# A change to a kernel

A Trainium2 kernel in raw Bass. Each change is traced through the code before it is run; then its result is given, and at the end why.

## The inputs

From the reference program:

~~~python
kernel_name = 'mk_flamingo_gated_d2_seqx_r8_ba0e2f'
~~~

The reference program's inputs, by name, type and shape:

~~~text
x: float32 [8, 56, 128]
ctx_1024: float32 [8, 1500, 128]
g_xattn: float32 [2]
g_ffn: float32 [2]
L0_ffn_w_q: float32 [128, 1024]
L0_ffn_keys: float32 [8, 32, 2, 64]
L0_ffn_w_down: float32 [8192, 128]
L0_ffn_w_up: float32 [8192, 128]
L1_xattn_Wq: float32 [128, 128]
L1_xattn_bq: float32 [128]
L1_xattn_Wk: float32 [128, 128]
L1_xattn_bk: float32 [128]
L1_xattn_Wv: float32 [128, 128]
L1_xattn_bv: float32 [128]
L1_xattn_Wo: float32 [128, 128]
L1_xattn_bo: float32 [128]
L1_ffn_W_router: float32 [128, 8]
L1_ffn_b_router: float32 [8]
L1_ffn_W1: float32 [8, 128, 512]
L1_ffn_b1: float32 [8, 512]
L1_ffn_W2: float32 [8, 512, 128]
L1_ffn_b2: float32 [8, 128]
~~~

## The kernel

This version passes the check below. Parts that the changes do not touch are left out, as marked.

~~~python
from contextlib import ExitStack
import concourse.bass as bass
from concourse import mybir
ALU = mybir.AluOpType
ACT = mybir.ActivationFunctionType
AX_X = mybir.AxisListType.X
F32 = mybir.dt.float32
BF16 = mybir.dt.bfloat16
F16 = mybir.dt.float16
I32 = mybir.dt.int32
U32 = mybir.dt.uint32
P = 128
# ... lines 13 to 16 left out
def build_gated_layers(nc, x_T, ctx_T, ctx_nat, g_xattn, g_ffn, weights, fold_w, w_tab, W1, W2, out):
    NB, NJ, D = out.shape
    NI = ctx_T.shape[1] // NB
    TOK = NB * NJ
    LB = P // NB
    C = 100
    NS = NI // C
    assert NS * C == NI and NS < LB and D == P
    BS = LB * (NJ + NS - 2)
    assert NI <= 2048
    STEPS = NJ + NS - 1
    PADJ = NS - 1
    JW = NJ + PADJ
    SLOT = C + 1
# ... lines 31 to 33 left out
    PIECE = 500
    NPIECE = NI // PIECE
# ... lines 36 to 40 left out
    TB = 5
# ... lines 42 to 44 left out
    STORES = 8
    DT_STEPS = PIECE // C
    NHK, NK = 8, 32
    FOLD = fold_w.shape[1] // 3 * 2
    NH = 16
    DH = D // NH
    HQ = NH * NJ
    NCH = -(-NI // P)
    VT, VTW = NH // 2, 2 * DH + 1
    VW = VT * VTW
    UNITS = NH // 2 * NPIECE
    PRODUCTS = ((0, 0), (1, 0), (2, 0), (0, 2), (0, 1), (1, 1))
    NPR = len(PRODUCTS) * 2 * DH
    KPIECE = 375
    KPB = NI // KPIECE
    NKP = NB * KPB
# ... lines 61 to 67 left out
    assert all(DUE[b * NCH + MAXROW_AT - 1] >= (b + 1) * UNITS for b in range(NB - 1))
    NE, F = W1.shape[0], W1.shape[2]
    FC = F // P
    TT = TOK // 4
# ... lines 72 to 78 stand in the diff
    FIRST_HOP_GROUP, LOOSE = 3, 4
    item = lambda n: n + (n >= 2)
    NITEMS = VG + 1
# ... lines 82 to 86 left out
    with ExitStack() as ctx:
        def sb(name, shape, dt=F32):
            return ctx.enter_context(nc.sbuf_tensor(name, shape, dt))
        def sem(name):
            return ctx.enter_context(nc.semaphore(name))
        banks = ctx.enter_context(nc.psum_tensor("banks", [P, 8, 512], F32))
        ps = [banks[:, i, :] for i in range(8)]
        ctxT = sb("ctxT", [P, NB * NI])
        N_DIST, N_NAT, N_JUMP, N_R = NB * BS + P, 4 * NS * D, NJ * C, (STEPS + 1) * SLOT
        arena = sb("arena", [P, N_DIST + N_NAT + N_JUMP + N_R])
# ... lines 97 to 100 left out
        N_B = TB * C
        NVALS = NCH * NB * VW + 32
# ... lines 103 to 112 left out
        o_fold = NVALS + 6 * HQ
# ... lines 114 to 118 left out
        R = arena[:, o_R:]
# ... lines 120 to 129 left out
        def later(rows, n, dt=F32):
# ... lines 131 to 145 left out
        ident = sb("ident", [P, P])
# ... lines 147 to 152 left out
        Wk_sb, cols = weight(D), weight(3)
        Wq_sb, Wv_sb = weight(D), weight(D)
        WoAB = weight(2 * D).rearrange("p (a d) -> p a d", a=2)
# ... lines 156 to 161 stand in the diff
        blk = sb("blk", [P, P])
        first = sb("first", [P, NB])
# ... lines 164 to 170 left out
        rowc2 = sb("rowc2", [C, NS])
        rowc21 = sb("rowc21", [C, NS])
# ... lines 173 to 175 left out
        ZW = STEPS + 1
        zt = mring[:, 0:NB * ZW].rearrange("p (b j) -> p b j", b=NB)
        hit_at = mring[:, NB * ZW:NB * ZW + 2 * SLOT]
# ... lines 179 to 186 stand in the diff
        Am = work[0:C, o_am:o_am + A_RING * 2 * NJ].rearrange("c (a n) -> c a n", a=A_RING)
        g4 = sb("g4", [P, 4])
        gt = sb("gt", [P, 4])
        x_tok = sb("x_tok", [TT, 4, D])
        xT = sb("xT", [P, TOK])
# ... lines 192 to 194 left out
        xnT = sb("xnT", [P, TOK])
# ... lines 196 to 211 left out
        gath = arena[0:TT, o_kp:o_kp + 4 * NHK * 2 * D].rearrange("p (t h d) -> p t h d", t=4, h=NHK)
# ... lines 213 to 215 left out
        KPW = NH // 2 * NI // 2
        kp_words = [ctxT[:, 0:KPW], ctxT[:, KPW:2 * KPW], arena[:, o_kp:o_kp + KPW]]
        KP = [w.bitcast(BF16).rearrange("p (m i) -> p m i", m=NH // 2) for w in kp_words]
        assert o_kp + 4 * NHK * 2 * D <= o_R + N_R and KPW <= 4 * NHK * 2 * D
        QP = arena[:, o_att + 2 * HQ:o_att + 6 * HQ].bitcast(BF16).rearrange(
            "p (m b n) -> p m b n", m=NH // 2, b=NB)
# ... lines 222 to 224 left out
        QS = later(P, 3 * 2 * TOK, BF16).rearrange("p (x n) -> p x n", x=3)
# ... lines 226 to 230 left out
        both = arena[:, o_att + 6 * HQ:o_att + 6 * HQ + 8 * NJ]
        assert o_att + 6 * HQ + 8 * NJ <= N_DIST + N_NAT + N_JUMP + N_R
        o_pick = o_att + 6 * HQ + 8 * NJ
        picks = arena[:, o_pick:o_pick + NH // 2 * 3 * NPR // 2].bitcast(BF16).rearrange(
            "p (m x n) -> p m x n", m=NH // 2, x=3)
# ... lines 236 to 238 left out
        OAB = QS.rearrange("p x n -> p (x n)").bitcast(F32)[:, 0:2 * TOK].rearrange("p (a n) -> p a n", a=2)
# ... lines 240 to 295 left out
        s_ex = sem("rows_summed")
        s_u = sem("sums_copied")
        s_uT = sem("sums_transposed")
# ... lines 299 to 301 left out
        s_tabs = sem("attention_tables_step")
# ... lines 303 to 306 left out
        s_kd = [sem(f"key_parts_stored{r}") for r in range(STORES)]
        s_kpl = [[sem(f"key_parts_loaded{r}_{half}") for half in range(2)] for r in range(3)]
        s_am = sem("path_starts_ready")
        s_pm = sem("path_masks_ready")
        s_qs = sem("queries_split")
# ... lines 312 to 318 stand in the diff
        s_xnk = sem("tokens_transposed")
        s_xnc = sem("tokens_copied")
        s_sim = sem("similarities_ready")
        s_picked = sem("similarities_used")
        s_idx = sem("experts_chosen")
# ... lines 324 to 327 left out
        s_up = sem("expert_rows_scaled")
        s_oT = sem("memory_output_transposed")
# ... lines 330 to 332 left out
        s_vp = sem("values_projected")
        s_vc = sem("values_copied")
        s_kp = sem("keys_projected")
        s_q = sem("queries_projected")
        s_q4 = sem("queries_of_heads_ready")
# ... lines 338 to 367 left out
        def piece(a, u):
            n, g = u // PAIRS, u % PAIRS
            return a.rearrange("p (b i) -> p b i", b=NB)[:, 2 * g:2 * g + 2, n * PIECE:(n + 1) * PIECE]
        def rises_of(k):
            o = N_B - C if k == NCODES - 1 else 0
            return rises[:, o:o + CODES[k][1] * C]
        def left_of(k):
            return left_last[:, :] if k == NCODES - 1 else left[k % 2][:, 0:CODES[k][1] * C]
        R_slot = lambda k, n, lo, cnt: view(R[:, :], [[SLOT, n], [1, cnt]], k * SLOT + lo)
        score_bank = lambda k: 3 + k % 3 if k < UNITS else k % 2
        score_ring = lambda k: 3 if k < UNITS else 2
        block = ctx.enter_context(nc.Block())
        @block.sync
        def _(sp):
            sp.dma_start(xT[:, :], x_T[:, :]).then_inc(s_x, 16)
# ... lines 383 to 388 stand in the diff
                sp.dma_start(key_parts[n // KPB, :, :, i:i + KPIECE].rearrange("x p i -> p x i"),
                             kq[n % STORES]).then_inc(s_kd[n % STORES], 16)
            for n in range(NKP):
                store_keys(n)
                if n == 4:
                    sp.wait_ge(s_turn, UN)
# ... lines 395 to 405 left out
            def load_key_parts(b):
                for c, (kx, _) in enumerate(PRODUCTS):
                    if b < 2 and c >= 2:
                        sp.wait_ge(s_kpl[b][c % 2], 16 * (c // 2))
                    sp.dma_start(KP[b % 3][c:NPR:len(PRODUCTS), :, :],
                                 key_parts[b, kx].rearrange("(m r) i -> r m i", r=2 * DH)
                                 ).then_inc(s_kpl[b % 3][c % 2], 16)
# ... lines 413 to 423 stand in the diff
            sp.wait_ge(s_s2, NCH * (NB - NB % 3))
            sp.dma_start(W1s, W1.rearrange("e d f -> d e f")).then_inc(s_w12, 16)
            sp.dma_start(W2s, W2.rearrange("e (c p) d -> p (e c) d", p=P)).then_inc(s_w12, 16)
            sp.wait_ge(s_fc, 1)
            sp.dma_start(out.rearrange("b j d -> (b j) d").rearrange("(t p) d -> p t d", t=4),
                         x_tok[:, :, :]).then_inc(s_out, 16)
            sp.wait_ge(s_out, 16)
        @block.gpsimd
        def _(pool):
            n = 0
            def done(ins):
# ... lines 435 to 440 stand in the diff
            done(nc.gpsimd.memset(blk[:, :], 1.0))
            done(nc.gpsimd.iota(twice[:, :], [[1, 2 * SLOT]], base=-int(OFF), channel_multiplier=0,
                                allow_small_or_imprecise_dtypes=True))
            done(nc.gpsimd.iota(rowc2[:, :], [[2 * SLOT, NS]], base=2 - int(OFF), channel_multiplier=2,
# ... lines 445 to 457 left out
            s_t = s_tabs
            done2 = lambda ins: ins.then_inc(s_t, 1)
# ... lines 460 to 471 left out
            for r in range(STORES):
                pool.wait_ge(s_kd[r], 16 * len(range(r, NKP, STORES)))
# ... lines 474 to 476 left out
            pool.wait_ge(s_eb, 1)
# ... lines 478 to 488 stand in the diff
            done2(nc.gpsimd.affine_select(out=identb, in_=identb, compare_op=ALU.not_equal, fill=1.0, base=0,
                                          pattern=[[-1, P]], channel_multiplier=1))
            pool.wait_ge(s_vp, item(2))
            nc.gpsimd.memset(picks, 0.0).then_inc(s_picks, 1)
            pool.wait_ge(s_picks, 1)
            own = ident[:, :].rearrange("p (m r) -> p m r", r=G)
            for c, (_, qx) in enumerate(PRODUCTS):
                nc.gpsimd.tensor_copy(picks[:, :, qx, c::len(PRODUCTS)], own).then_inc(s_picks, 1)
            for t in range(4):
                pool.wait_ge(s_idx, t + 1)
                for h in range(NHK):
                    c = t * NHK + h
# ... lines 501 to 518 stand in the diff
            for part in range(3):
# ... lines 520 to 526 stand in the diff
                steps += 1
# ... lines 528 to 547 left out
        def _(act):
# ... lines 549 to 594 left out
            def values_copied(n):
                b, i = n // (NCH // 4), n % (NCH // 4)
                if 4 * n == split:
                    act.wait_ge(s_vz, 5)
                act.wait_ge(s_vp, item(n) + 1)
                tail = NI - (NCH - 1) * P if i == NCH // 4 - 1 else P
                for r, c0, c1 in ((P, 0, 4),) if tail == P else ((P, 0, 3), (tail, 3, 4)):
                    dst = vals[0:r, (b * NCH + 4 * i + c0) * VW:(b * NCH + 4 * i + c1) * VW].rearrange(
                        "p (c g w) -> p c g w", g=VT, w=VTW)
                    last = nc.scalar.activation(
                        dst[:, :, :, 0:2 * DH],
                        ps[item(n) % 2][0:r, c0 * D:c1 * D].rearrange("p (c g w) -> p c g w", g=VT, w=2 * DH),
                        ACT.Copy)
                last.then_inc(s_vc, 1)
# ... lines 609 to 636 left out
            for n in range(NKP, NKP + 2):
                key_step(n)
            act.wait_ge(s_small, 32)
            nc.scalar.activation(gt[:, :], g4[:, :], ACT.Tanh).then_inc(s_gate, 1)
# ... lines 641 to 653 stand in the diff
                for par in range(2):
                    nc.scalar.activation(U[64 * par:64 * par + NJ, g, :], ps[SUM_BANK[g]][64 * par:64 * par + NJ, 0:D],
                                         ACT.Copy).then_inc(s_u, 1)
            def deviation(k):
                lo, hi = LN_COLS[k]
                act.wait_ge(s_var, k + 2)
                nc.scalar.activation(rstd[:, lo:hi], ps[LN_BANK[k]][:, lo:hi], ACT.Sqrt, bias=epsc[:, 0:1]
# ... lines 661 to 667 stand in the diff
            def up(t):
                act.wait_ge(s_coef, t + 1)
                for h in range(NHK):
                    nc.scalar.activation(gath[:, t, h, D:], gath[:, t, h, D:], ACT.Copy, scale=hcol[:, t, h:h + 1]
                                         ).then_inc(s_up, 1)
            def queries(t):
                lo, hi = TILE_COLS[t]
                act.wait_ge(s_q, t + 1)
                q4 = Qm.rearrange("p (b a q) -> p b a q", b=NB, a=2)
                for a in range(2):
                    last = nc.scalar.activation(q4[:, 2 * t:2 * t + 2, a, :],
                                                ps[0][:, lo:hi].rearrange("p (b q) -> p b q", q=NJ), ACT.Identity,
                                                bias=bqh[:, a:a + 1], scale=hm[:, a:a + 1])
                last.then_inc(s_q4, 1)
            def query_rows(t):
                for p in range(NH // 4):
# ... lines 684 to 713 stand in the diff
            def head_sums(b):
# ... lines 715 to 724 left out
            for b in range(NB):
                for c in range(NCH):
# ... lines 727 to 729 left out
                    rows = min(P, NI - c * P)
# ... lines 731 to 733 left out
                    nc.scalar.activation(
                        Pt[0:rows, g % 2, :].rearrange("p (a n) -> p a n", a=2),
                        banks[0:rows, 2 + 2 * (g % 2):4 + 2 * (g % 2), 0:HQ // 2], ACT.Exp,
                        scale=float(DH) ** -0.5).then_inc(s_exp, 1)
# ... lines 738 to 772 left out
        def _(ve):
# ... lines 774 to 810 left out
            def centre(k):
                lo, hi = LN_COLS[k]
                ve.wait_ge(s_mean, k + 2)
                link(nc.vector.tensor_tensor(xc[:, lo:hi], xT[:, lo:hi], ps[LN_BANK[k]][:, lo:hi], ALU.subtract))
                nc.vector.tensor_tensor(xsq[:, lo:hi], xc[:, lo:hi], xc[:, lo:hi], ALU.mult).then_inc(s_cen, 1)
            def scale(k):
                lo, hi = LN_COLS[k]
                ve.wait_ge(s_std, k + 2)
                link(nc.vector.reciprocal(rstd[:, lo:hi], rstd[:, lo:hi]))
                nc.vector.tensor_tensor(xnT[:, lo:hi], xc[:, lo:hi], rstd[:, lo:hi], ALU.mult).then_inc(s_xn, 1)
# ... lines 821 to 842 left out
            def d2_of(u):
# ... lines 844 to 847 left out
                nc.vector.tensor_scalar(sd[:, u % D_RING, :], ps[4 + u % 2][:, 0:PIECE], bbc[:, g:g + 1], 0.0,
                                        ALU.add, ALU.max).then_inc(s_d2, 1)
# ... lines 850 to 872 stand in the diff
                    ve.wait_ge(s_sim, t + 1)
                    sims = ps[7][0:TT, :].rearrange("p (g k) -> p g k", k=NK)
                    eq = prod[0:TT, 0:2 * NHK * NK]
# ... lines 876 to 889 left out
                def down(t):
                    ve.wait_ge(s_xnc, t + 1)
                    ve.wait_ge(s_gath[t], 16 * NHK)
                    link(nc.vector.tensor_tensor(pr, gath[:, t, :, 0:D], x_tok[:, t, :].unsqueeze(1).broadcast_to(
                        [TT, NHK, D]), ALU.mult))
                def dots(t):
                    nc.vector.tensor_reduce(hcol[:, t, :], pr, AX_X, ALU.add).then_inc(s_hcol, 1)
                    ve.wait_ge(s_hcol, t + 1)
                def coefficients(t):
                    ve.wait_ge(s_gelu, t + 1)
                    nc.vector.tensor_tensor(hcol[:, t, :], hcol[:, t, :], score[:, t, :], ALU.mult).then_inc(s_coef, 1)
                def add_memory(t):
                    lo, hi = TILE_COLS[t]
                    ve.wait_ge(s_oT, t + 1)
                    nc.vector.scalar_tensor_tensor(out=xT[:, lo:hi], in0=ps[0][:, lo:hi], scalar=gt[:, 2:3],
                                                   in1=xT[:, lo:hi], op0=ALU.mult, op1=ALU.add).then_inc(s_xr, 1)
                    ve.wait_ge(s_xr, 5 + t)
                def split_queries(t):
                    ve.wait_ge(s_q4, t + 1)
                    lo, hi = 4 * NJ * t, 4 * NJ * (t + 1)
                    q, parts = Qm[:, lo:hi], QS[:, :, lo:hi]
                    link(nc.vector.tensor_copy(parts[:, 0, :], q))
# ... lines 912 to 972 stand in the diff
                nc.vector.tensor_reduce(mx3[:, b % 2, u // NPIECE, u % NPIECE:u % NPIECE + 1],
                                        ps[score_bank(k)][0:2 * NJ, 0:PIECE], AX_X, ALU.max).then_inc(s_mx, 1)
            def attention_layer():
                def split_maxima(b, step):
                    if step == 0:
                        ve.wait_ge(s_mx, UNITS * (b + 1))
# ... lines 979 to 1052 left out
            def expert_layer():
# ... lines 1054 to 1083 left out
                for e in range(NE):
# ... lines 1085 to 1087 left out
                    ins = nc.vector.scalar_tensor_tensor(
# ... lines 1089 to 1178 left out
        def _(pe):
            def mean_of(k):
                lo, hi = LN_COLS[k]
                nc.tensor.matmul(ps[LN_BANK[k]][:, lo:hi], meanw[:, :], xT[:, lo:hi], start=True, stop=True
                                 ).then_inc(s_mean, 1)
            def variance_of(k):
                lo, hi = LN_COLS[k]
                pe.wait_ge(s_cen, k + 3)
                nc.tensor.matmul(ps[LN_BANK[k]][:, lo:hi], meanw[:, :], xsq[:, lo:hi], start=True, stop=True
                                 ).then_inc(s_var, 1)
            def dots(u):
                n, g = u // PAIRS, u % PAIRS
                pe.wait_ge(s_ctx[u], 16)
                if u < 2:
                    pe.wait_ge(s_xm, u + 1)
                else:
                    pe.wait_ge(s_d2, u - 1)
                for h in range(2):
                    nc.tensor.matmul(ps[4 + u % 2][h * J64:(h + 1) * J64, 0:PIECE], xm2[:, 2 * g + h, :],
                                     piece(ctxT, u)[:, h, :], start=True, stop=False, skip_group_check=True)
                pe.wait_ge(s_sq, u + 1)
                for h in range(2):
                    last = nc.tensor.matmul(ps[4 + u % 2][h * J64:(h + 1) * J64, 0:PIECE], ones[:, 0:J64],
                                            sqT[:, u % SQ_RING, h, :], start=False, stop=True,
                                            skip_group_check=True)
                last.then_inc(s_dot, 1)
# ... lines 1205 to 1320 left out
            for half in range(2):
                last = nc.tensor.matmul(ps[4 + half][0:C, 0:NB // 2 * ZW], ones[:, 0:C],
                                        zt[:, half * NB // 2:(half + 1) * NB // 2, :].rearrange("p b j -> p (b j)"),
                                        start=True, stop=True)
            last.then_inc(s_eb, 1)
            def sums(g, slabs):
                for s in slabs:
                    if s == 0:
                        pe.wait_ge(s_nat2[2 * g], 16)
# ... lines 1330 to 1349 stand in the diff
                if t == 0:
                    pe.wait_ge(s_vc, 3)
                else:
                    pe.wait_ge(s_idx, t)
# ... lines 1354 to 1376 stand in the diff
                    pe.wait_ge(s_vc, NITEMS)
                for h in range(NHK):
                    pe.wait_ge(s_up, t * NHK + h + 1)
                    last = nc.tensor.matmul(ps[0][:, lo:hi], gath[:, t, h, D:], ident[0:TT, 0:TT],
                                            start=(h == 0), stop=(h == NHK - 1))
                last.then_inc(s_oT, 1)
            def queries(t):
                lo, hi = TILE_COLS[t]
                pe.wait_ge(s_xn, 5 + t)
                nc.tensor.matmul(ps[0][:, lo:hi], Wq_sb, xnT[:, lo:hi], start=True, stop=True).then_inc(s_q, 1)
            def query_rows(t):
# ... lines 1388 to 1403 stand in the diff
                for half in range(2):
                    last = nc.tensor.matmul(ps[1][:, lo:hi], WoAB[:, half, :], OAB[:, half, lo:hi],
                                            start=(half == 0), stop=(half == 1))
                last.then_inc(s_wo, 1)
            def row_scores(b, u):
                k = b * UNITS + u
                if u == 0:
                    for half in range(2):
# ... lines 1412 to 1424 stand in the diff
                if b >= 2:
                    pe.wait_ge(s_ob, b - 1)
                for pair in range(NH // 2):
                    last = nc.tensor.transpose(maxrows[b % 2][:, pair, :], npart[:, pair, :],
                                               identb[0:2 * NJ, 0:2 * NJ])
                last.then_inc(s_nmt, 1)
            def weigh_values(g):
                b, c = g // NCH, g % NCH
                rows = min(P, NI - c * P)
# ... lines 1434 to 1436 left out
                for t in range(VT):
                    q, o = 32 * (t % 4), (t // 4) * 2 * NJ
                    v0 = (g * VT + t) * VTW
                    last = nc.tensor.matmul(ps[6 + b % 2][q:q + 32, o:o + 2 * NJ], vals[0:rows, v0:v0 + 32],
                                            Pt[0:rows, g % 2, 2 * t * NJ:2 * (t + 1) * NJ],
# ... lines 1442 to 1477 stand in the diff
                    if g >= 2:
                        pe.wait_ge(s_exp, g - 1)
                    units = [(1 + k // UNITS, k % UNITS) for k in range(DUE[g - 1] if g else 0, DUE[g])]
                    for m in range(NH // 2):
                        if m % 4 == 0 and len(units) > 1:
                            row_scores(*units.pop(0))
# ... lines 1484 to 1491 stand in the diff
                    if g >= 1:
# ... lines 1493 to 1562 left out
def laid_weights(inputs, np):
# ... lines 1564 to 1569 left out
    NE = v("ffn_b2").shape[0]
# ... lines 1571 to 1604 left out
~~~

## The check

Each version is built for the chip and then run in the instruction-level simulator with its race detector on. The run must end, and the outputs must be finite and agree with the reference within bounds. A version can fail by a data race, a semaphore race, a deadlock, NaN or inf, wrong values, a read of memory that it has not written, or a refusal by the build. The simulator fills memory that was never written with NaN and refuses most reads of bytes that still belong to an earlier tile.

## Change 1, to the kernel above

~~~diff
--- before.py
+++ after.py
@@ -72,7 +72,8 @@
     CUT = 3 * TT
     TILE_COLS = tuple((t * TT, (t + 1) * TT) for t in range(4))
     LN_COLS = ((0, TOK),) + 2 * TILE_COLS + ((0, CUT), (CUT, TOK))
-    LN_BANK = (0,) + 4 * (6,) + 4 * (0,) + (0, 3)
+    LN_BANK = (0, 6, 3, 2, 6) + 4 * (0,) + (0, 3)
+    QR_BANK = (1, 2, 6, 7)
     ATT = 9
     VG = NCH // 4 * NB
     VALUES_IN = {NTB - 2: range(2), NTB - 1: range(2, 3)}
@@ -156,6 +157,10 @@
         bvAB, Wr, b1s, b2s, brB = weight(2), weight(W1.shape[0]), weight(NE * F // P), weight(NE), weight(NE)[0:TT, :]
         assert at == weights.shape[1]
         key_parts = nc.dram_tensor("key_parts", (NB, 3, P, NI), BF16, kind="Internal").ap()
+        ones_row = nc.dram_tensor("ones_row", (NH // 2, NI), BF16, kind="Internal").ap()
+        ONE_P = 16
+        ones_src = arena[0:ONE_P, N_DIST:N_DIST + NH // 2 * NI // 2 // ONE_P]
+        assert NH // 2 * NI // 2 // ONE_P <= N_B
         G = 2 * DH
         meanw = sb("meanw", [P, P])
         ones = sb("ones", [P, P])
@@ -179,8 +184,13 @@
         EB = work[0:C, 6 * N_B:6 * N_B + NB * ZW].rearrange("c (b j) -> c b j", b=NB)
         assert NB * ZW + 2 * SLOT <= 2 * N_B and NB * ZW <= 2 * N_B
         o_pm = o_kp + 3 * NW - o_R
-        assert o_pm + 2 * NS * 2 * NJ <= N_R
-        Pm = R[0:C, o_pm:o_pm + 2 * NS * 2 * NJ].rearrange("c (r s n) -> c r s n", r=2, s=NS)
+        Pm = R[0:C, o_pm:o_pm + NS * 2 * NJ].rearrange("c (s n) -> c s n", s=NS)
+        A3_RING = 5
+        o_a3 = o_pm + NS * 2 * NJ
+        assert o_a3 + A3_RING * 6 * NJ <= N_R
+        Am3 = R[0:C, o_a3:o_a3 + A3_RING * 6 * NJ].rearrange("c (r n) -> c r n", r=A3_RING)
+        Pm3 = arena[0:C, NVALS:NVALS + NS * 6 * NJ].rearrange("c (s n) -> c s n", s=NS)
+        assert NVALS + NS * 6 * NJ <= o_fold
         U = work[:, 8 * N_B:8 * N_B + NB // 2 * D].rearrange("p (t d) -> p t d", d=D)
         o_am = 8 * N_B + NB // 2 * D
         A_RING = 8
@@ -312,7 +322,9 @@
         s_ql = sem("query_parts_laid")
         s_qpa = sem("query_parts_copied_by_act")
         s_picks = sem("row_picks_ready")
-        s_one = sem("ones_rows_ready")
+        s_ones = sem("ones_filled")
+        s_oned = sem("ones_stored")
+        s_one = [sem(f"ones_rows_loaded{r}") for r in range(3)]
         s_wqT = sem("memory_query_weights_loaded")
         s_vz = sem("value_tiles_filled")
         s_xr = sem("hidden_state_updated")
@@ -383,6 +395,9 @@
             for u in range(UN):
                 sp.dma_start(piece(ctxT, u), piece(ctx_T, u)).then_inc(s_ctx[u], 16)
             sp.dma_start(wts[:, :], weights[:, :]).then_inc(s_w, 16)
+            sp.wait_ge(s_ones, 1)
+            sp.dma_start(ones_row.rearrange("m i -> (m i)").rearrange("(p w) -> p w", p=ONE_P), ones_src.bitcast(BF16)
+                         ).then_inc(s_oned, 16)
             def store_keys(n):
                 sp.wait_ge(s_kx[2], n + 1)
                 i = n % KPB * KPIECE
@@ -413,11 +428,18 @@
             for r in range(STORES):
                 sp.wait_ge(s_kd[r], 16 * len(range(r, NKP, STORES)))
             sp.wait_ge(s_ex, NB // 2)
+            def load_ones(r):
+                sp.dma_start(KP[r][NPR:NPR + 3, :, :], ones_row.unsqueeze(0).broadcast_to([3, NH // 2, NI])
+                             ).then_inc(s_one[r], 16)
+            sp.wait_ge(s_oned, 16)
             load_key_parts(0)
+            load_ones(0)
             sp.wait_ge(s_vp, NITEMS)
             load_key_parts(1)
+            load_ones(1)
             sp.wait_ge(s_oT, 4)
             load_key_parts(2)
+            load_ones(2)
             for b in range(3, NB):
                 sp.wait_ge(s_s2, NCH * (b - 2))
                 load_key_parts(b)
@@ -435,6 +457,8 @@
                 nonlocal n
                 n += 1
                 ins.then_inc(s_pool, 1)
+            nc.gpsimd.memset(ones_src, 1.0 + 0x3F80 / 2.0 ** 23).then_inc(s_ones, 1)
+            pool.wait_ge(s_ones, 1)
             done(nc.gpsimd.memset(ident[:, :], 0.0))
             done(nc.gpsimd.iota(pidx[:, :], [[1, 1]], base=0, channel_multiplier=1))
             done(nc.gpsimd.memset(first[:, :], 0.0))
@@ -478,11 +502,9 @@
             done2(nc.gpsimd.iota(kiota, [[0, 2 * NHK], [1, NK]], base=-NK, channel_multiplier=0,
                                  allow_small_or_imprecise_dtypes=True))
             pool.wait_ge(s_t, 5)
-            done2(nc.gpsimd.memset(QP[NPR:P, :, :, :], 0.0))
-            pool.wait_ge(s_t, 6)
             done2(nc.gpsimd.memset(sel, 0.0))
             done2(nc.gpsimd.memset(identb, 0.0))
-            pool.wait_ge(s_t, 8)
+            pool.wait_ge(s_t, 7)
             selv = sel.rearrange("p (t m) -> p t m", m=32)
             done2(nc.gpsimd.affine_select(out=selv, in_=selv, compare_op=ALU.not_equal, fill=1.0, base=-2 * DH,
                                           pattern=[[-32, 4], [0, 32]], channel_multiplier=1))
@@ -501,18 +523,9 @@
                     nc.gpsimd.indirect_dma_start(
                         out=gath[:, t, h, :], out_offset=None, in_=w_tab[:, :],
                         in_offset=bass.IndirectOffsetOnAxis(ap=idx[:, c:c + 1], axis=0)).then_inc(s_gath[t], 16)
-            pool.wait_ge(s_t, 10)
-            pool.wait_ge(s_ex, NB // 2)
+            pool.wait_ge(s_t, 9)
+            pool.wait_ge(s_oT, 4)
             pool.wait_ge(s_picks, 1 + len(PRODUCTS))
-            for r in range(3):
-                if r == 2:
-                    pool.wait_ge(s_oT, 4)
-                if r:
-                    pool.wait_ge(s_one, r)
-                if r == 1:
-                    pool.wait_ge(s_vp, NITEMS)
-                nc.gpsimd.memset(kp_words[r][NPR:P, :], 1.0 + 0x3F80 / 2.0 ** 23).then_inc(s_one, 1)
-            pool.wait_ge(s_one, 3)
             nc.gpsimd.iota(eiota[:, :, :], [[0, 4], [1, NE]], base=-NE, channel_multiplier=0,
                            allow_small_or_imprecise_dtypes=True).then_inc(s_et, 1)
             nc.gpsimd.memset(sele, 0.0).then_inc(s_et, 1)
@@ -520,7 +533,7 @@
                 pool.wait_ge(s_et, 2 + part)
                 nc.gpsimd.affine_select(out=sele, in_=sele, compare_op=ALU.not_equal, fill=1.0, base=-part * NE,
                                         pattern=[[-1, NE], [0, P]], channel_multiplier=1).then_inc(s_et, 1)
-            pool.wait_ge(s_t, 10)
+            pool.wait_ge(s_t, 9)
             steps = 0
             def step(ins):
                 nonlocal steps
@@ -641,13 +654,19 @@
             nc.scalar.activation(warm[:, :], epsc[:, :], ACT.Sqrt)
             for n in range(FIRST_HOP_GROUP, VG - LOOSE):
                 values_copied(n)
-            def path_starts(g, slabs):
+            def path_starts(slabs):
                 for s in slabs:
-                    i = g * NS + s
-                    if i >= A_RING:
-                        act.wait_ge(s_pm, i - A_RING + 1)
-                    nc.scalar.activation(Am[:, i % A_RING, :].rearrange("c (b j) -> c b j", j=NJ),
-                                         EB[:, 2 * g:2 * g + 2, s:s + NJ], ACT.Relu, scale=-1.0,
+                    if s >= A_RING:
+                        act.wait_ge(s_pm, s - A_RING + 1)
+                    nc.scalar.activation(Am[:, s % A_RING, :].rearrange("c (b j) -> c b j", j=NJ),
+                                         EB[:, 0:2, s:s + NJ], ACT.Relu, scale=-1.0,
+                                         bias=rowc21[:, s:s + 1]).then_inc(s_am, 1)
+            def other_starts(slabs):
+                for s in slabs:
+                    if s >= A3_RING:
+                        act.wait_ge(s_pm, NS + s - A3_RING + 1)
+                    nc.scalar.activation(Am3[:, s % A3_RING, :].rearrange("c (b j) -> c b j", j=NJ),
+                                         EB[:, 2:NB, s:s + NJ], ACT.Relu, scale=-1.0,
                                          bias=rowc21[:, s:s + 1]).then_inc(s_am, 1)
             def path_sums(g):
                 act.wait_ge(s_ex, g + 1)
@@ -661,7 +680,7 @@
                                      ).then_inc(s_std, 1)
             def tokens_copied(t):
                 act.wait_ge(s_xnk, t + 1)
-                nc.scalar.activation(x_tok[:, t, :], ps[6][0:TT, 0:D], ACT.Copy).then_inc(s_xnc, 1)
+                nc.scalar.activation(x_tok[:, t, :], ps[LN_BANK[1 + t]][0:TT, 0:D], ACT.Copy).then_inc(s_xnc, 1)
             def gelu(t):
                 act.wait_ge(s_hcol, t + 1)
                 nc.scalar.activation(hcol[:, t, :], hcol[:, t, :], ACT.Gelu).then_inc(s_gelu, 1)
@@ -684,30 +703,48 @@
                     act.wait_ge(s_ql, t * NH // 4 + p + 1)
                     nc.scalar.activation(
                         QP[0:NPR, 2 * p:2 * p + 2, 2 * t:2 * t + 2, :],
-                        ps[1 + p % 2][0:NPR, 0:8 * NJ].rearrange("p (m b n) -> p m b n", m=2, b=2), ACT.Copy
+                        ps[QR_BANK[p]][0:NPR, 0:8 * NJ].rearrange("p (m b n) -> p m b n", m=2, b=2), ACT.Copy
                         ).then_inc(s_qpa, 1)
             act.wait_ge(s_ebc, 2)
-            path_starts(0, range(NS))
-            for t in range(4):
-                if t < 3:
-                    path_starts(t + 1, range(A_RING))
-                path_sums(t)
-                deviation(1 + t)
-                if t < 3:
-                    path_starts(t + 1, range(A_RING, NS))
-                else:
-                    gelu(0)
-                    up(0)
-                tokens_copied(t)
-                values_copied(VG - LOOSE + t)
-            for t in range(4):
-                if t < 3:
-                    gelu(t + 1)
-                deviation(5 + t)
-                if t < 3:
-                    up(t + 1)
-                queries(t)
-                query_rows(t)
+            path_starts(range(NS))
+            other_starts(range(A3_RING))
+            path_sums(0)
+            deviation(1)
+            other_starts(range(A3_RING, NS))
+            tokens_copied(0)
+            path_sums(1)
+            path_sums(2)
+            deviation(2)
+            tokens_copied(1)
+            path_sums(3)
+            deviation(3)
+            tokens_copied(2)
+            values_copied(VG - LOOSE)
+            deviation(4)
+            gelu(0)
+            values_copied(VG - LOOSE + 1)
+            tokens_copied(3)
+            up(0)
+            values_copied(VG - LOOSE + 2)
+            values_copied(VG - LOOSE + 3)
+            deviation(5)
+            gelu(1)
+            up(1)
+            queries(0)
+            query_rows(0)
+            gelu(2)
+            deviation(6)
+            up(2)
+            queries(1)
+            query_rows(1)
+            deviation(7)
+            queries(2)
+            query_rows(2)
+            gelu(3)
+            up(3)
+            deviation(8)
+            queries(3)
+            query_rows(3)
             def maxima_rows(b):
                 act.wait_ge(s_nmt, b + 1)
                 nc.scalar.activation(QP[NPR:NPR + 3, :, b, :], maxrows[b % 2], ACT.Copy).then_inc(s_nmc, 1)
@@ -850,23 +887,28 @@
             for u in range(PAIRS + 2):
                 d2_of(u)
             def memory_layer():
-                def masks(g, slabs):
+                def masks(slabs):
                     for s in slabs:
-                        i = g * NS + s
-                        if s == 0 and g >= 2:
-                            ve.wait_ge(s_ex, g - 1)
-                        ve.wait_ge(s_am, i + 1)
+                        ve.wait_ge(s_am, s + 1)
                         nc.vector.scalar_tensor_tensor(
-                            out=Pm[:, g % 2, s, :].rearrange("c (b j) -> c b j", j=NJ),
-                            in0=EB[:, 2 * g:2 * g + 2, s + 1:s + 1 + NJ], scalar=rowc2[:, s:s + 1],
-                            in1=Am[:, i % A_RING, :].rearrange("c (b j) -> c b j", j=NJ), op0=ALU.is_ge, op1=ALU.min
+                            out=Pm[:, s, :].rearrange("c (b j) -> c b j", j=NJ),
+                            in0=EB[:, 0:2, s + 1:s + 1 + NJ], scalar=rowc2[:, s:s + 1],
+                            in1=Am[:, s % A_RING, :].rearrange("c (b j) -> c b j", j=NJ), op0=ALU.is_ge, op1=ALU.min
+                            ).then_inc(s_pm, 1)
+                def other_masks(slabs):
+                    for s in slabs:
+                        ve.wait_ge(s_am, NS + s + 1)
+                        nc.vector.scalar_tensor_tensor(
+                            out=Pm3[:, s, :].rearrange("c (b j) -> c b j", j=NJ),
+                            in0=EB[:, 2:NB, s + 1:s + 1 + NJ], scalar=rowc2[:, s:s + 1],
+                            in1=Am3[:, s % A3_RING, :].rearrange("c (b j) -> c b j", j=NJ), op0=ALU.is_ge, op1=ALU.min
                             ).then_inc(s_pm, 1)
                 def add_alignment(t):
                     ve.wait_ge(s_uT, t + 1)
                     lo, hi = TILE_COLS[t]
                     x3 = xT[:, lo:hi].rearrange("p (a j) -> p a j", j=NJ)
                     nc.vector.scalar_tensor_tensor(
-                        out=x3, in0=ps[6][:, t * P:(t + 1) * P].rearrange("p (a j) -> p a j", a=2)[:, :, 0:NJ],
+                        out=x3, in0=ps[LN_BANK[1 + t]][:, 0:P].rearrange("p (a j) -> p a j", a=2)[:, :, 0:NJ],
                         scalar=gt[:, 0:1], in1=x3, op0=ALU.mult, op1=ALU.add).then_inc(s_xr, 1)
                     ve.wait_ge(s_xr, t + 1)
                 def choose(t):
@@ -912,61 +954,74 @@
                     link(nc.vector.tensor_tensor(q, q, parts[:, 0, :], ALU.subtract))
                     link(nc.vector.tensor_copy(parts[:, 1, :], q))
                     nc.vector.tensor_tensor(parts[:, 2, :], q, parts[:, 1, :], ALU.subtract).then_inc(s_qs, 1)
-                masks(0, range(NS))
-                for t in range(4):
-                    add_alignment(t)
-                    if t < 3:
-                        masks(t + 1, range(4))
-                    else:
-                        down(0)
-                    centre(1 + t)
-                    if t < 3:
-                        masks(t + 1, range(4, A_RING))
-                    else:
-                        dots(0)
-                    scale(1 + t)
-                    if t < 3:
-                        masks(t + 1, range(A_RING, NS))
-                    else:
-                        coefficients(0)
-                    if t == 0:
-                        ve.wait_ge(s_tabs, 5)
-                    choose(t)
-                for t in range(2):
-                    down(t + 1)
-                    add_memory(t)
-                    dots(t + 1)
-                    centre(5 + t)
-                    coefficients(t + 1)
-                    scale(5 + t)
-                    split_queries(t)
-                for u in range(3):
-                    reduce_scores(0, u)
+                beside = iter(range(UNITS))
+                def some_maxima(count):
+                    for _ in range(count):
+                        reduce_scores(0, next(beside))
+                masks(range(NS))
+                for r in range(STORES):
+                    ve.wait_ge(s_kd[r], 16 * len(range(r, NKP, STORES)))
+                add_alignment(0)
+                other_masks(range(3))
+                centre(1)
+                other_masks(range(3, A3_RING))
+                scale(1)
+                other_masks(range(A3_RING, NS))
+                ve.wait_ge(s_tabs, 5)
+                choose(0)
+                add_alignment(1)
+                centre(2)
+                add_alignment(2)
+                scale(2)
+                centre(3)
+                choose(1)
+                scale(3)
+                add_alignment(3)
+                down(0)
+                centre(4)
+                dots(0)
+                choose(2)
+                scale(4)
+                coefficients(0)
+                choose(3)
+                add_memory(0)
+                down(1)
+                centre(5)
+                dots(1)
+                scale(5)
+                coefficients(1)
+                split_queries(0)
+                add_memory(1)
+                down(2)
+                centre(6)
+                dots(2)
+                some_maxima(1)
+                scale(6)
+                coefficients(2)
+                some_maxima(2)
+                split_queries(1)
+                some_maxima(2)
+                add_memory(2)
+                some_maxima(1)
+                centre(7)
+                some_maxima(2)
+                scale(7)
+                some_maxima(2)
+                split_queries(2)
                 down(3)
-                add_memory(2)
-                reduce_scores(0, 3)
+                some_maxima(1)
                 dots(3)
-                centre(7)
-                reduce_scores(0, 4)
+                some_maxima(1)
                 coefficients(3)
-                reduce_scores(0, 5)
-                scale(7)
-                reduce_scores(0, 6)
-                reduce_scores(0, 7)
-                split_queries(2)
-                reduce_scores(0, 8)
-                reduce_scores(0, 9)
+                some_maxima(4)
                 add_memory(3)
-                reduce_scores(0, 10)
+                some_maxima(1)
                 centre(8)
-                for u in (11, 12):
-                    reduce_scores(0, u)
+                some_maxima(2)
                 scale(8)
-                for u in (13, 14, 15):
-                    reduce_scores(0, u)
+                some_maxima(2)
                 split_queries(3)
-                for u in range(16, UNITS):
-                    reduce_scores(0, u)
+                some_maxima(3)
             def reduce_scores(b, u):
                 k = b * UNITS + u
                 ve.wait_ge(s_s1, k + 1)
@@ -1330,20 +1385,21 @@
                         pe.wait_ge(s_nat2[2 * g + 1], 16)
                         if g >= 2:
                             pe.wait_ge(s_u, 2 * (g - 1))
-                    pe.wait_ge(s_pm, NS * g + s + 1)
+                    pe.wait_ge(s_pm, NS * min(g, 1) + s + 1)
                     for par in range(2):
                         b = 2 * g + par
                         last = nc.tensor.matmul(ps[SUM_BANK[g]][64 * par:64 * par + NJ, 0:D],
-                                                Pm[:, g % 2, s, par * NJ:(par + 1) * NJ],
+                                                (Pm3[:, s, (b - 2) * NJ:(b - 1) * NJ] if g else
+                                                 Pm[:, s, par * NJ:(par + 1) * NJ]),
                                                 nat[b][:, s * D:(s + 1) * D],
                                                 start=(s == 0), stop=(s == NS - 1), skip_group_check=True)
                 if slabs[-1] == NS - 1:
                     last.then_inc(s_ex, 1)
             def sums_transposed(t):
                 pe.wait_ge(s_u, 2 * (t + 1))
-                if t >= 1:
-                    pe.wait_ge(s_xnc, t)
-                nc.tensor.transpose(ps[6][:, t * P:(t + 1) * P], U[:, t, :], ident[:, :]).then_inc(s_uT, 1)
+                if t == 3:
+                    pe.wait_ge(s_xnc, 1)
+                nc.tensor.transpose(ps[LN_BANK[1 + t]][:, 0:P], U[:, t, :], ident[:, :]).then_inc(s_uT, 1)
             def similarities(t):
                 lo, hi = TILE_COLS[t]
                 pe.wait_ge(s_xn, 1 + t)
@@ -1354,23 +1410,45 @@
                 nc.tensor.matmul(ps[7][0:TT, :], xnT[:, lo:hi], fold[:, :], start=True, stop=True).then_inc(s_sim, 1)
             def tokens(t):
                 lo, hi = TILE_COLS[t]
-                nc.tensor.transpose(ps[6][0:TT, 0:D], xnT[:, lo:hi], ident[:, :]).then_inc(s_xnk, 1)
-            sums(0, range(NS))
-            for t in range(4):
-                sums_transposed(t)
+                nc.tensor.transpose(ps[LN_BANK[1 + t]][0:TT, 0:D], xnT[:, lo:hi], ident[:, :]).then_inc(s_xnk, 1)
+            def mean_of_tile(t):
                 pe.wait_ge(s_xr, t + 1)
                 mean_of(1 + t)
-                if t < 3:
-                    sums(t + 1, range(4))
-                variance_of(1 + t)
-                if t < 3:
-                    sums(t + 1, range(4, A_RING))
-                similarities(t)
-                tokens(t)
-                if t < 3:
-                    sums(t + 1, range(A_RING, NS))
+            def loose_values(t):
                 for i in range(4 * (VG - LOOSE + t), 4 * (VG - LOOSE + t + 1)):
                     value(i)
+            sums(0, range(NS))
+            sums_transposed(0)
+            mean_of_tile(0)
+            sums(1, range(3))
+            variance_of(1)
+            sums(1, range(3, A3_RING))
+            similarities(0)
+            tokens(0)
+            sums(1, range(A3_RING, NS))
+            sums(2, range(8))
+            sums_transposed(1)
+            mean_of_tile(1)
+            sums(2, range(8, NS))
+            variance_of(2)
+            sums_transposed(2)
+            sums(3, range(8))
+            mean_of_tile(2)
+            similarities(1)
+            tokens(1)
+            sums(3, range(8, NS))
+            variance_of(3)
+            sums_transposed(3)
+            similarities(2)
+            mean_of_tile(3)
+            tokens(2)
+            loose_values(0)
+            variance_of(4)
+            loose_values(1)
+            similarities(3)
+            tokens(3)
+            loose_values(2)
+            loose_values(3)
             def heads_summed(t):
                 lo, hi = TILE_COLS[t]
                 if t == 0:
@@ -1388,16 +1466,20 @@
                 pe.wait_ge(s_qs, t + 1)
                 if t == 0:
                     pe.wait_ge(s_picks, 1 + len(PRODUCTS))
+                    pe.wait_ge(s_xnc, 4)
+                    pe.wait_ge(s_idx, 4)
+                else:
+                    pe.wait_ge(s_qpa, t * NH // 4)
                 cols0 = 4 * NJ * t
-                for p in range(NH // 4):
-                    if t or p >= 2:
-                        pe.wait_ge(s_qpa, t * NH // 4 + p - 1)
-                    for m in (2 * p, 2 * p + 1):
-                        for x in range(3):
-                            last = nc.tensor.matmul(ps[1 + p % 2][0:NPR, m % 2 * 4 * NJ:(m % 2 + 1) * 4 * NJ],
-                                                    picks[:, m, x, :], QS[:, x, cols0:cols0 + 4 * NJ],
+                for m2 in range(2):
+                    for x in range(3):
+                        for p in range(NH // 4):
+                            last = nc.tensor.matmul(ps[QR_BANK[p]][0:NPR, m2 * 4 * NJ:(m2 + 1) * 4 * NJ],
+                                                    picks[2 * G * p:2 * G * (p + 1), 2 * p + m2, x, :],
+                                                    QS[2 * G * p:2 * G * (p + 1), x, cols0:cols0 + 4 * NJ],
                                                     start=(x == 0), stop=(x == 2))
-                    last.then_inc(s_ql, 1)
+                            if m2 == 1 and x == 2:
+                                last.then_inc(s_ql, 1)
             def project_output(part):
                 lo, hi = LN_COLS[ATT + part]
                 pe.wait_ge(s_ob, hi // NJ)
@@ -1412,13 +1494,10 @@
                         pe.wait_ge(s_kpl[b % 3][half], 16 * len(PRODUCTS) // 2 * (b // 3 + 1))
                     if b == 0:
                         pe.wait_ge(s_qpa, NH // 4)
-                    elif b < 3:
-                        pe.wait_ge(s_one, b + 1)
                 if k % UNITS >= score_ring(k) or k > UNITS:
                     pe.wait_ge(s_mx, k - score_ring(k) + 1)
-                rows = NPR if b == 0 else P
-                nc.tensor.matmul(ps[score_bank(k)][0:2 * NJ, 0:PIECE], QP[0:rows, u // NPIECE, b, :],
-                                 KP[b % 3][0:rows, u // NPIECE, (u % NPIECE) * PIECE:(u % NPIECE + 1) * PIECE],
+                nc.tensor.matmul(ps[score_bank(k)][0:2 * NJ, 0:PIECE], QP[0:NPR, u // NPIECE, b, :],
+                                 KP[b % 3][0:NPR, u // NPIECE, (u % NPIECE) * PIECE:(u % NPIECE + 1) * PIECE],
                                  start=True, stop=True).then_inc(s_s1, 1)
             def maxima_to_rows(b):
                 pe.wait_ge(s_np, b + 1)
@@ -1442,36 +1521,53 @@
                                             start=(c == 0 and t < 4), stop=(c == NCH - 1),
                                             skip_group_check=True)
                 last.then_inc(s_pv, 1)
-            for t in range(2):
-                heads_summed(t)
-                pe.wait_ge(s_xr, 5 + t)
-                mean_of(5 + t)
-                variance_of(5 + t)
-                queries(t)
-                query_rows(t)
             beside = iter(range(UNITS))
             def some_scores(count):
                 for _ in range(count):
                     row_scores(0, next(beside))
-            some_scores(3)
-            for t in range(2, 4):
-                heads_summed(t)
-                some_scores(1)
+            def mean_of_memory(t):
                 pe.wait_ge(s_xr, 5 + t)
                 mean_of(5 + t)
-                some_scores(1 if t == 2 else 2)
-                variance_of(5 + t)
-                some_scores(2)
-                queries(t)
-                some_scores(2)
-                query_rows(t)
-                some_scores(1 if t == 2 else UNITS - 17)
+            heads_summed(0)
+            mean_of_memory(0)
+            variance_of(5)
+            queries(0)
+            heads_summed(1)
+            query_rows(0)
+            mean_of_memory(1)
+            some_scores(2)
+            variance_of(6)
+            some_scores(1)
+            queries(1)
+            some_scores(2)
+            heads_summed(2)
+            query_rows(1)
+            some_scores(1)
+            mean_of_memory(2)
+            some_scores(2)
+            variance_of(7)
+            some_scores(1)
+            queries(2)
+            some_scores(1)
+            query_rows(2)
+            some_scores(6)
+            heads_summed(3)
+            some_scores(1)
+            mean_of_memory(3)
+            some_scores(2)
+            variance_of(8)
+            some_scores(1)
+            queries(3)
+            some_scores(2)
+            query_rows(3)
+            some_scores(2)
             pe.wait_ge(s_qpa, NH)
-            pe.wait_ge(s_tabs, 10)
-            pe.wait_ge(s_one, 1)
+            pe.wait_ge(s_tabs, 9)
             maxima_to_rows(0)
             for b in range(NB):
                 pe.wait_ge(s_nmc, b + 1)
+                if b < 3:
+                    pe.wait_ge(s_one[b], 16)
                 for c in range(NCH):
                     g = b * NCH + c
                     rows = min(P, NI - c * P)
@@ -1484,8 +1580,8 @@
                         bank = ps[2 + 2 * (g % 2) + m // (NH // 4)]
                         o = m % (NH // 4) * 2 * NJ
                         last = nc.tensor.matmul(bank[0:rows, o:o + 2 * NJ],
-                                                KP[b % 3][:, m, c * P:c * P + rows],
-                                                QP[:, m, b, :], start=True, stop=True)
+                                                KP[b % 3][0:NPR + 3, m, c * P:c * P + rows],
+                                                QP[0:NPR + 3, m, b, :], start=True, stop=True)
                     last.then_inc(s_s2, 1)
                     for unit in units:
                         row_scores(*unit)
~~~

### Trace

1. The hunks in order.
   - `LN_BANK` moves tiles 0..3 to banks 6, 3, 2, 6. `QR_BANK = (1, 2, 6, 7)` is new.
   - DRAM `ones_row` and its staging `ones_src` (arena from N_DIST) are new.
   - `Pm` becomes single. `Am3` (5 slots, in R) and `Pm3` (arena from NVALS) are new.
   - `s_ones`, `s_oned` and three `s_one` are new.
   - SP stores the ones and loads them into KP rows 96..98. Pool fills `ones_src` and drops the QP and KP memsets, so the tables count ends at 9.
   - ACT is reordered: `path_starts`, `other_starts`, tokens from `LN_BANK`, query rows from `QR_BANK`.
   - DVE is reordered: `masks`, `other_masks`, `some_maxima`.
   - PE is reordered: sums, transposes, `heads_summed`, `query_rows` by 32-row slices. `row_scores` reads 0:NPR, the batch loop's matmuls that raise `s_s2` read 0:NPR+3.

2. Sizes. KPIECE 375 and C 100 with NI ≤ 2048 and NS < LB fit NI = 1500, NB = 8, NS = 15. Then NPIECE = 3, UNITS = 24, NPR = 96, NCH = 12, VG = 24, NVALS = 12·8·136+32 = 13088. `Pm3` takes 90·NJ words, and o_fold lies 96·NJ past NVALS, so it fits.

3. Ones data. 1.0 + 0x3F80/2^23 has the bits 0x3F803F80, two bf16 ones. 8·1500/2/16 = 375 words make 750 bf16 per partition, 16·750 = 12000 = 8·1500. The load fills rows 96..98 after `sp.wait_ge(s_oned, 16)`, and PE's batch loop waits `s_one[b]` for b < 3. Later key loads write rows c:96:6 only, so the ones survive. QP rows 96..98 come from `maxima_rows` before `s_nmc`. Rows 99..127 are no longer read. Closed.

4. Who rewrites `ones_src` while the store DMA may still read it? `s_oned` is waited on only by SP, after `s_ex` reaches NB//2. N_DIST = 128·(NJ+14), and 8·NJ ≤ 512 bounds NJ by 64, so N_DIST ≤ 9984. If vals starts at arena word 0, as the NVALS offsets suggest, items 0..19 cover words up to 20·4·136 = 10880. The word at N_DIST then belongs to an item that ACT copies before `path_starts`, and whether the printed waits order that copy after the store depends on lines left out. The lines that place vals and any earlier tenant are left out. This is a probable read-against-write gap, though in time the store is issued very early.

5. Table count: one `done2` (QP) is removed and the waits drop from 8, 10 to 7, 9, including `pe.wait_ge(s_tabs, 9)`. Consistent.

6. Deadlock in the alignment.
   - ACT gives s_am 15, then 20. Slots s ≥ 5 wait s_pm 15+s-4: s=5 needs 16, s=14 needs 25.
   - DVE makes masks 16..18 after `add_alignment(0)`, which needs s_uT 1. That needs s_u 2 from `path_sums(0)`, issued after the five free starts. No cycle.
   - PE `sums(1, range(3))` needs s_pm 18, `variance_of(1)` needs `centre(1)`, and `sums(2)` needs s_pm ≤ 30.
   - `path_sums(2)` needs s_ex 3, met because `sums(2, range(8, NS))` waits for nothing later.
   - `sums_transposed(3)` needs s_u 8 and s_xnc 1, both issued by ACT earlier. `similarities(3)` needs s_idx 3, from `choose(2)`, before `scale(4)` on DVE. Closed.

7. Deadlock in the memory part. PE score counts 2+1+2+1+2+1+1+6+1+2+1+2+2 = 24. DVE counts 1+2+2+1+2+2+1+1+4+1+2+2+3 = 24. Before `heads_summed(3)` PE has issued 16 scores, the last of which needs s_mx 13. DVE reduces 16 before `add_memory(3)`. The count matches and nothing waits backwards.

8. `query_rows` operands. For m = 2p+m2 the nonzero rows of `picks` are 16m..16m+15, inside 32p..32p+31, so the slice drops only zeros. The four row tiles write banks 1, 2, 6, 7, one each, so two row tiles never share a bank. The start of m2 = 1 clears bits of a finished group only. Earlier readers of 2, 6, 7 are covered by `s_xnc` 4 and `s_idx` 4, and bank 1 by `s_vc` NITEMS in `heads_summed(0)`. Score bank 3 is covered by the same waits. SUM_BANK is left out, so its overlap with banks 2 and 3 cannot be judged.

9. Bank 0 in the new PE order:
   `queries(0)` / `heads_summed(1)` / `query_rows(0)`.
   PE `queries(0)` writes `ps[0][:, lo:hi]` and raises s_q 1. ACT `queries(0)` waits `s_q` 1, reads `ps[0][:, lo:hi]` in two activations, and raises s_q4. Formerly PE ran `query_rows(0)` first, whose `pe.wait_ge(s_qs, 1)` follows DVE's `s_q4` wait, so the ACT reads had ended before `heads_summed(1)` wrote bank 0.

10. What now orders `heads_summed(1)` after those reads? Its waits are `s_vc` only at t = 0 and `pe.wait_ge(s_up, t * NHK + h + 1)`, here 9..16. On ACT `up(1)` stands before `queries(0)`. So s_up 16 is reached before the read begins, and no wait includes s_q4. PE's eighth matmul, released by s_up 16, and ACT's first activation, released by the earlier s_q 1 and the end of `up(1)`, become ready together.

11. Do different columns excuse it? The read covers columns 0..TT-1 and the write TT..2TT-1, on all 128 partitions of bank 0. The Trainium skill's PSUM page says a TensorE write and a ScalarE read in one bank and quadrant collide even at disjoint columns, and that the bank must be guarded, not the address. So columns do not close it.

12. The same form recurs: PE `queries(1)`, then `some_scores(2)`, then `heads_summed(2)`, with ACT `up(2)` before `queries(1)`. The scores wait only on s_mx, which DVE raises independently of s_q4 for tile 1 (`split_queries(1)` comes between maxima 3 and 4, but the scores before `heads_summed(2)` reach only k = 4, needing s_mx 2). Open again. `heads_summed(3)` follows `query_rows(2)` and is ordered.

13. Other bank 0 accesses close: the `add_memory(0)` read by s_xr 5, `centre(5)` by s_cen, `deviation(5)` through s_std and s_xn, `mean_of_memory(1)` after `query_rows(0)`.

14. Ranking: the bank 0 conflict between ACT `queries(0)` and PE `heads_summed(1)` rests wholly on printed lines and overlaps in time on the natural schedule. The `ones_src` reuse is met earlier but depends on lines left out, and it is also a data race. No deadlock or wrong count was found. The forecast is a data race, most firmly as a PSUM bank conflict on bank 0. The remaining doubt is whether the detector objects to disjoint columns of a bank.

Verdict before the run: it fails with a data race (chance of passing: 27 in 100).

### Result

The version failed with a data race.

~~~text
PsumBankConflict: PSUM bank conflict (core 0): Activation READ(banks) and the earlier PE WRITE(banks) both use PSUM bank 0, partitions 0-31, and nothing orders them: the earlier instruction is PE instruction #654 and engine Activation is only synchronized with PE instructions through #653.
Prior Instruction I-4257 :  PE Matmult wait:S[expert_rows_scaled]>=9 out=[dt.float32@banks_set+112:[[4096, 128], [1, 112]]] in=[dt.float32@ident_set:[[128, 112], [1, 112]], dt.float32@arena_set+22240:[[29411, 112], [1, 128]]] start_tensor_calc=True stop_tensor_calc=False tile_size=(128, 128) tile_position=(0, 0) 
Current Instruction I-1010 : ACT Activation wait:S[queries_projected]>=1 out=[dt.float32@arena_set+13088:[[29411, 128], [112, 2], [1, 56]]] in=[dt.float32@banks_set:[[4096, 128], [1, 112]], dt.float32@bqh_set:[[2, 128], [1, 1]], dt.float32@hm_set:[[2, 128], [1, 1]], 0] func=ActivationFunctionType.Identity 
~~~

## Trying a fix

Steps 9 to 12 found this fault. PE #654, waiting `expert_rows_scaled` >= 9, is `heads_summed(1)`'s first matmul; Activation I-1010 is `queries(0)`, ordered only through #653. Later tiles must wait `s_q4` for the preceding tile's reads, `heads_summed(2)` included.

~~~diff
--- before.py
+++ after.py
@@ -1454,4 +1454,6 @@
                 if t == 0:
                     pe.wait_ge(s_vc, NITEMS)
+                else:
+                    pe.wait_ge(s_q4, t)
                 for h in range(NHK):
                     pe.wait_ge(s_up, t * NHK + h + 1)
~~~

`s_q4` reaches t only after both ACT reads of tile t-1, so tiles 1 and 2 are closed. PE has already issued `queries(t - 1)` and the earlier `query_rows`, so ACT can reach that increment: no cycle. Tile 3 was already ordered. The risk is a second fault later in the attention, such as reuse of banks or the ones rows through left-out tenants. Chance of passing: 77 in 100.

The patched version passed the check.

The run confirms that the added `s_q4` wait closes the conflict, and no further fault appeared; it was not run on a chip. The patch cures the fault and gives up the overlap of `heads_summed(1)` and `heads_summed(2)` with the preceding ACT reads. "Later tiles must wait `s_q4`" is too wide: tile 3 has `query_rows(2)` and its `s_qs` wait. Moving each call behind its `query_rows` would also serve, untested.

## Why change 1 failed

The deciding rule is on the Trainium skill's PSUM page: a TensorE write and a ScalarE read in one bank and quadrant collide even at disjoint columns. Before the change, `query_rows(t - 1)` came first on PE, and its `s_qs` wait ran through `split_queries(t - 1)` and so behind `s_q4`. On a chip such a collision ends in error 1004 and mostly wrong reads, so a run there would go wrong if the two overlap in time (not run).

The trace in hindsight. The forecast was right. Steps 9 to 11 decided it, and they hold: they name this pair of stages, the missing `s_q4` wait and the column point.

The arena row of 29411 agrees with step 2's NS = 15 and NB = 8: with NJ = 56, 8960 + 7680 + 5600 + 7171 = 29411. The message settles step 14's doubt about disjoint columns.

Step 4's probable gap, which rested on left-out lines, was not borne out, nor was step 14's "it is also a data race": the patched version keeps that `ones_src` code and passes, so the simulator finds no race there. Step 8 left SUM_BANK open, and the pass reports no conflict from it. Step 12's second pair, `heads_summed(2)` against ACT `queries(1)`, is not named by the message; the patched version orders it by `s_q4` 2.

To carry over. When PE work on the next tile is moved ahead of a step that waited on another engine's read of a shared PSUM bank, check whether any remaining wait covers that read. Different columns of the bank do not excuse its absence.
